# Gated cross-attention: the epilogue's residual add shared between GpSimd and VectorE, the 0.5 folded into the projection weights, start-up and epilogue orders rearranged

A Trainium2 kernel in raw Bass, reviewed for correctness before it was run.

## The reference

~~~python
import numpy as np
import jax
import jax.numpy as jnp
def _softmax(x, axis=-1):
    return jax.nn.softmax(x, axis=axis)
def _gelu(x):
    return jax.nn.gelu(x, approximate=True)
def _silu(x):
    return jax.nn.silu(x)
def _sigmoid(x):
    return jax.nn.sigmoid(x)
def _layernorm(x, axis=-1, eps=1e-05):
    m = jnp.mean(x, axis=axis, keepdims=True)
    v = jnp.var(x, axis=axis, keepdims=True)
    return (x - m) / jnp.sqrt(v + eps)
def _scatter_add(tgt, idx, src, axis=0):
    return tgt.at[idx].add(src)
def _segment_sum(src, seg, n):
    return jax.ops.segment_sum(src, seg, n)
kernel_name = 'mk_xattn_seq_d1_seqx_r4_6d6ed5'
def setup_inputs(seed: int=0):
    np.random.seed(seed)
    _w = jnp.asarray
    def _rec_inputs():
        import jax
        import jax.numpy as jnp
        _rk = jax.random.key(seed)
        x = -0.000125 + 0.9999 * jax.random.normal(jax.random.fold_in(_rk, 1), (4, 512, 512), jnp.float32)
        _lenS = 512 - jax.random.randint(jax.random.fold_in(_rk, 7), (4,), 0, max(1, 512 // 4) + 1, jnp.int32)
        _lenS2 = 512 - jax.random.randint(jax.random.fold_in(_rk, 8), (4,), 0, max(1, 512 // 4) + 1, jnp.int32)
        _ctx_1024P = jax.random.normal(jax.random.fold_in(_rk, 11), (4, 16, 256), jnp.float32)
        _ctx_1024c = jax.random.dirichlet(jax.random.fold_in(_rk, 511), 0.3 * jnp.ones((16,), jnp.float32), (4, 512))
        _ctx_1024t = jnp.einsum('bsk,bkd->bsd', _ctx_1024c, _ctx_1024P)
        _ctx_1024t = _ctx_1024t * jax.lax.rsqrt(jnp.mean(jnp.square(_ctx_1024t)) + 1e-12) * 0.953939
        ctx_1024 = 4.13588e-05 + 0.999923 * (_ctx_1024t + 0.3 * jax.random.normal(jax.random.fold_in(_rk, 611), (4, 512, 256), jnp.float32))
        return (x, ctx_1024)
    x, ctx_1024 = _rec_inputs()
    def _L0_xattn_setup():
        import jax, jax.numpy as jnp
        import numpy as np
        EPS = 1e-06
        def _rmsnorm(x, w):
            var = jnp.mean(jnp.square(x), axis=-1, keepdims=True)
            return x * jax.lax.rsqrt(var + EPS) * w
        key = jax.random.key(seed)
        ks = jax.random.split(key, 6)
        B, N, M = (4, 1024, 512)
        d_model, memory_dim = (512, 256)
        hidden_states = jax.random.normal(ks[0], (B, N, d_model), dtype=jnp.float32)
        memory = jax.random.normal(ks[1], (B, M, memory_dim), dtype=jnp.float32)
        W_mem = jax.random.normal(ks[2], (d_model, memory_dim), dtype=jnp.float32) / np.sqrt(memory_dim)
        W_gate = jax.random.normal(ks[3], (d_model, 2 * d_model), dtype=jnp.float32) / np.sqrt(2 * d_model)
        b_gate = jax.random.normal(ks[4], (d_model,), dtype=jnp.float32) * 0.01
        norm_w = jnp.ones((d_model,), dtype=jnp.float32)
        return {'hidden_states': hidden_states, 'memory': memory, 'W_mem': W_mem, 'W_gate': W_gate, 'b_gate': b_gate, 'norm_w': norm_w}
    _L0_xattn_all = _L0_xattn_setup()
    _L0_xattn_in = {k: v for k, v in _L0_xattn_all.items() if k in ('W_mem', 'W_gate', 'b_gate', 'norm_w')}
    del _L0_xattn_all
    return {'x': x, 'ctx_1024': ctx_1024, 'L0_xattn_W_mem': _L0_xattn_in['W_mem'], 'L0_xattn_W_gate': _L0_xattn_in['W_gate'], 'L0_xattn_b_gate': _L0_xattn_in['b_gate'], 'L0_xattn_norm_w': _L0_xattn_in['norm_w']}
def reference(x, ctx_1024, L0_xattn_W_mem, L0_xattn_W_gate, L0_xattn_b_gate, L0_xattn_norm_w):
    import jax
    import jax.numpy as jnp
    def _L0_xattn_ref(hidden_states, memory, W_mem, W_gate, b_gate, norm_w):
        import jax, jax.numpy as jnp
        import numpy as np
        EPS = 1e-06
        def _rmsnorm(x, w):
            var = jnp.mean(jnp.square(x), axis=-1, keepdims=True)
            return x * jax.lax.rsqrt(var + EPS) * w
        D = hidden_states.shape[-1]
        memory_proj = jnp.einsum('bme,de->bmd', memory, W_mem)
        scores = jnp.einsum('bnd,bmd->bnm', hidden_states, memory_proj) / jnp.sqrt(jnp.float32(D))
        attn = jax.nn.softmax(scores, axis=-1)
        memory_context = jnp.einsum('bnm,bmd->bnd', attn, memory_proj)
        gate_input = jnp.concatenate([hidden_states, memory_context], axis=-1)
        gate = jax.nn.sigmoid(jnp.einsum('bnf,df->bnd', gate_input, W_gate) + b_gate)
        fused = hidden_states + gate * memory_context
        return _rmsnorm(fused, norm_w)
    x = _L0_xattn_ref(x, ctx_1024, L0_xattn_W_mem, L0_xattn_W_gate, L0_xattn_b_gate, L0_xattn_norm_w)
    return x
_drawn_inputs = setup_inputs
def setup_inputs(seed=0):
    import zlib
    import numpy as np
    out = dict(_drawn_inputs(seed))
    spreads = {'L0_xattn_norm_w': (1.0, 0.2)}
    factors = {'L0_xattn_b_gate': 50.787}
    for name, (base, spread) in spreads.items():
        noise = np.random.default_rng([zlib.crc32(name.encode()), seed]).standard_normal(out[name].shape)
        drawn = base * np.exp(spread * noise) if base else spread * noise
        out[name] = jnp.asarray(drawn.astype(out[name].dtype))
    for name, factor in factors.items():
        out[name] = (out[name] * factor).astype(out[name].dtype)
    return out
~~~

## The kernel before

This version passed the check below.

~~~python
from contextlib import ExitStack
import concourse.bass as bass
from concourse import mybir
F32 = mybir.dt.float32
F32R = mybir.dt.float32r
BF16 = mybir.dt.bfloat16
ALU = mybir.AluOpType
ACT = mybir.ActivationFunctionType
AX = mybir.AxisListType
P = 128
EPS = 1e-6
def bass_gated_cross_attention(
    nc: bass.Bass,
    x: bass.AP,
    x_t: bass.AP,
    ctx: bass.AP,
    ctx_t: bass.AP,
    w_mem: bass.AP,
    w_mem_t: bass.AP,
    w_gate_t: bass.AP,
    b_gate: bass.AP,
    norm_w: bass.AP,
    out: bass.AP,
):
    B, N, D = x.shape
    M = ctx_t.shape[3]
    E = w_mem.shape[2]
    KD, KE, KM, TN = D // P, E // P, M // P, N // P
    SCALE = float(D) ** -0.5
    PIECES = [(n, slice(0, D)) for n in range(TN - 1)] + [(TN - 1, slice(0, D // 2)), (TN - 1, slice(D // 2, D))]
    NP = len(PIECES)
    assert N == 512 and M == 512 and D == 512 and KE == 2 and TN == 4 and KM == 4
    with ExitStack() as stack:
        def sb(name, shape, dt=F32):
            return stack.enter_context(nc.sbuf_tensor(name, shape, dt))
        def sem(name):
            return stack.enter_context(nc.semaphore(name))
        def hi_lo(name, shape):
            return sb(name + "_hi", shape, F32R), sb(name + "_lo", shape, F32R)
        xt_raw = sb("xt_raw", [P, KD, N])
        ctxt_raw = sb("ctxt_raw", [P, KE, M])
        ctx_raw = sb("ctx_raw", [P, KM, E])
        wm_raw = sb("wm_raw", [P, KD, E])
        wmt_raw = sb("wmt_raw", [P, KE, D])
        wgt_raw = sb("wgt_raw", [P, 2 * KD, D])
        rows = sb("rows", [P, TN, D])
        bias = sb("bias", [P, D])
        normw = sb("normw", [P, D])
        xt_hi, xt_lo = hi_lo("xt", [P, KD, N])
        ctxt_hi, ctxt_lo = hi_lo("ctxt", [P, KE, M])
        ctx_hi, ctx_lo = hi_lo("ctx", [P, KM, E])
        wm_hi, wm_lo = hi_lo("wm", [P, KD, E])
        wmt_hi, wmt_lo = hi_lo("wmt", [P, KE, D])
        wg1_hi, wg1_lo = hi_lo("wg1", [P, KD, D])
        wg2_hi, wg2_lo = hi_lo("wg2", [P, KD, D])
        wgm_hi, wgm_lo = hi_lo("wgm", [P, KE, D])
        xw_hi, xw_lo = hi_lo("xw", [P, KE, N])
        pt_hi, pt_lo = hi_lo("pt", [P, KM, N])
        ct_hi, ct_lo = hi_lo("ct", [P, KE, N])
        prob = sb("prob", [P, TN, M])
        neg_max = sb("neg_max", [P, TN])
        row_sum = sb("row_sum", [P, TN])
        inv_sum = sb("inv_sum", [P, TN])
        z = sb("z", [P, 2, D])
        v = sb("v", [P, 2, D])
        mean_sq = sb("mean_sq", [P, NP])
        mean_eps = sb("mean_eps", [P, NP])
        rstd = sb("rstd", [P, TN])
        minus_half = sb("minus_half", [P, 1])
        eps = sb("eps", [P, 1])
        ident = sb("ident", [P, P])
        warm = sb("warm", [P, 512], BF16)
        gate = [stack.enter_context(nc.psum_tensor(f"gate{n}", [P, D], F32)) for n in range(TN)]
        work = [stack.enter_context(nc.psum_tensor(f"work{n}", [P, 512], F32)) for n in range(4)]
        xw_bank = [work[0], work[1]]
        tile_bank = [work[2], work[3], work[0], work[1]]
        ct_bank = [work[2], work[3]]
        wgm_bank = [work[0], work[1]]
        context_bank = [work[0], work[1], work[2], work[3], work[1]]
        wm_loaded = [sem(f"wm_loaded{i}") for i in range(3)]
        xt0_loaded = [sem(f"xt0_loaded{k}") for k in range(KD)]
        wgt_loaded = [sem(f"wgt_loaded{i}") for i in range(4)]
        ctxt_loaded = sem("ctxt_loaded")
        ctx_loaded = sem("ctx_loaded")
        wmt_loaded = sem("wmt_loaded")
        xt_loaded = sem("xt_loaded")
        x_loaded = sem("x_loaded")
        bias_loaded = sem("bias_loaded")
        normw_loaded = sem("normw_loaded")
        wm_hi_done = sem("wm_hi_done")
        wm_ready = sem("wm_ready")
        xt_hi_done = sem("xt_hi_done")
        xt_ready = sem("xt_ready")
        wg1_hi_done = sem("wg1_hi_done")
        wg1_ready = sem("wg1_ready")
        ctxt_hi_done = sem("ctxt_hi_done")
        ctxt_ready = sem("ctxt_ready")
        ctx_ready = sem("ctx_ready")
        wmt_ready = sem("wmt_ready")
        wg2_ready = sem("wg2_ready")
        ctx_hi_done = sem("ctx_hi_done")
        wg2_hi_done = sem("wg2_hi_done")
        wmt_hi_done = sem("wmt_hi_done")
        xt_used = sem("xt_used")
        xw_done = sem("xw_done")
        xw_hi_done = sem("xw_hi_done")
        xw_ready = sem("xw_ready")
        scores_done = sem("scores_done")
        max_done = sem("max_done")
        exp_done = sem("exp_done")
        inv_done = sem("inv_done")
        prob_ready = sem("prob_ready")
        pt_done = sem("pt_done")
        pt_hi_done = sem("pt_hi_done")
        pt_ready = sem("pt_ready")
        ct_done = sem("ct_done")
        ct_hi_done = sem("ct_hi_done")
        ct_ready = sem("ct_ready")
        wgm_done = sem("wgm_done")
        wgm_hi_done = sem("wgm_hi_done")
        wgm_ready = sem("wgm_ready")
        gate_done = sem("gate_done")
        context_done = sem("context_done")
        z_done = sem("z_done")
        tanh_done = sem("tanh_done")
        v_done = sem("v_done")
        fused_done = sem("fused_done")
        mean_done = sem("mean_done")
        eps_done = sem("eps_done")
        rstd_done = sem("rstd_done")
        rows_done = sem("rows_done")
        stored = [sem(f"stored{i}") for i in range(NP)]
        zero_done = sem("zero_done")
        ident_done = sem("ident_done")
        warm_done = sem("warm_done")
        consts_done = sem("consts_done")
        WARM_UP = 8
        WM_LOADS = [slice(0, 1), slice(1, 2), slice(2, 4)]
        block = stack.enter_context(nc.Block())
        @block.sync
        def _(sp):
            for i, ks in enumerate(WM_LOADS):
                sp.dma_start(wm_raw[:, ks, :], w_mem[:, ks, :]).then_inc(wm_loaded[i], 16)
                for k in range(ks.start, ks.stop):
                    sp.dma_start(xt_raw[:, k, :], x_t[0, :, k, :]).then_inc(xt0_loaded[k], 16)
            for i in range(2):
                ks = slice(2 * i, 2 * i + 2)
                sp.dma_start(wgt_raw[:, ks, :], w_gate_t[:, ks, :]).then_inc(wgt_loaded[i], 16)
            sp.dma_start(ctxt_raw[:, :, :], ctx_t[0]).then_inc(ctxt_loaded, 16)
            sp.dma_start(ctx_raw[:, :, :], ctx[0]).then_inc(ctx_loaded, 16)
            for i in range(2, 4):
                ks = slice(2 * i, 2 * i + 2)
                sp.dma_start(wgt_raw[:, ks, :], w_gate_t[:, ks, :]).then_inc(wgt_loaded[i], 16)
            sp.dma_start(wmt_raw[:, :, :], w_mem_t).then_inc(wmt_loaded, 16)
            sp.dma_start(bias[:, :], b_gate.partition_broadcast(P)).then_inc(bias_loaded, 16)
            sp.dma_start(rows[:, :, :], x[0].rearrange("(t p) d -> p t d", p=P)).then_inc(x_loaded, 16)
            sp.dma_start(normw[:, :], norm_w.partition_broadcast(P)).then_inc(normw_loaded, 16)
            def store_rows(b):
                for i, (n, cols) in enumerate(PIECES):
                    sp.wait_ge(rows_done, NP * b + i + 1)
                    sp.dma_start(out[b, n * P:(n + 1) * P, cols], rows[:, n, cols]).then_inc(stored[i], 16)
            with sp.Fori(0, B - 1) as b:
                sp.wait_ge(xt_ready, KD * (b + 1))
                sp.dma_start(xt_raw[:, :, :], x_t[b + 1]).then_inc(xt_loaded, 16)
                sp.wait_ge(ctxt_ready, KE * (b + 1))
                sp.dma_start(ctxt_raw[:, :, :], ctx_t[b + 1]).then_inc(ctxt_loaded, 16)
                sp.wait_ge(ctx_ready, KM * (b + 1))
                sp.dma_start(ctx_raw[:, :, :], ctx[b + 1]).then_inc(ctx_loaded, 16)
                store_rows(b)
                for i in range(NP):
                    sp.wait_ge(stored[i], 16 * (b + 1))
                sp.dma_start(rows[:, :, :], x[b + 1].rearrange("(t p) d -> p t d", p=P))\
                    .then_inc(x_loaded, 16)
            store_rows(B - 1)
            for i in range(NP):
                sp.wait_ge(stored[i], 16 * B)
        @block.gpsimd
        def _(pool):
            nc.gpsimd.memset(ident[:, :], 0.0).then_inc(zero_done, 1)
            nc.gpsimd.memset(minus_half[:, :], -0.5).then_inc(consts_done, 1)
            nc.gpsimd.memset(eps[:, :], EPS).then_inc(consts_done, 1)
            pool.wait_ge(zero_done, 1)
            nc.gpsimd.affine_select(out=ident[:, :], in_=ident[:, :], compare_op=ALU.not_equal, fill=1.0,
                                    base=0, pattern=[[-1, P]], channel_multiplier=1).then_inc(ident_done, 1)
            def remainder(lo, raw, hi, ready, slices):
                nc.gpsimd.tensor_tensor(lo, raw, hi.bitcast(F32), ALU.subtract).then_inc(ready, slices)
            def remainders_of_ctx(b):
                for i in range(2):
                    ks = slice(2 * i, 2 * i + 2)
                    pool.wait_ge(ctx_hi_done, 2 * b + i + 1)
                    remainder(ctx_lo[:, ks, :], ctx_raw[:, ks, :], ctx_hi[:, ks, :], ctx_ready, 2)
            def remainders_of_ctxt(b):
                for e in range(KE):
                    pool.wait_ge(ctxt_hi_done, KE * b + e + 1)
                    remainder(ctxt_lo[:, e, :], ctxt_raw[:, e, :], ctxt_hi[:, e, :], ctxt_ready, 1)
            def inverse_rms(b):
                for i, (n, cols) in enumerate(PIECES):
                    before = eps[:, :] if cols.start == 0 else mean_eps[:, i - 1:i]
                    pool.wait_ge(mean_done, NP * b + i + 1)
                    if cols.start > 0:
                        pool.wait_ge(eps_done, NP * b + i)
                    nc.gpsimd.tensor_tensor(mean_eps[:, i:i + 1], mean_sq[:, i:i + 1], before, ALU.add)\
                        .then_inc(eps_done, 1)
                    if cols.stop == D:
                        pool.wait_ge(eps_done, NP * b + i + 1)
                        nc.gpsimd.tensor_tensor(rstd[:, n:n + 1], mean_eps[:, i:i + 1], minus_half[:, :],
                                                ALU.pow).then_inc(rstd_done, 1)
            remainders_of_ctxt(0)
            for k in range(KD):
                pool.wait_ge(wg2_hi_done, k + 1)
                remainder(wg2_lo[:, k, :], wgt_raw[:, KD + k, :], wg2_hi[:, k, :], wg2_ready, 1)
            remainders_of_ctx(0)
            for e in range(KE):
                pool.wait_ge(wmt_hi_done, e + 1)
                remainder(wmt_lo[:, e, :], wmt_raw[:, e, :], wmt_hi[:, e, :], wmt_ready, 1)
            pool.wait_ge(consts_done, 2)
            with pool.Fori(1, B) as b:
                remainders_of_ctxt(b)
                for k in range(KD):
                    pool.wait_ge(xt_hi_done, KD * b + k + 1)
                    remainder(xt_lo[:, k, :], xt_raw[:, k, :], xt_hi[:, k, :], xt_ready, 1)
                remainders_of_ctx(b)
                inverse_rms(b - 1)
            inverse_rms(B - 1)
        @block.scalar
        def _(act):
            for k in range(KD):
                act.wait_ge(wm_loaded[min(k, 2)], 16)
                nc.scalar.activation(wm_hi[:, k, :], wm_raw[:, k, :], ACT.Copy).then_inc(wm_hi_done, 1)
                act.wait_ge(xt0_loaded[k], 16)
                nc.scalar.activation(xt_hi[:, k, :], xt_raw[:, k, :], ACT.Copy).then_inc(xt_hi_done, 1)
            for k in range(KD):
                act.wait_ge(wgt_loaded[k // 2], 16)
                nc.scalar.activation(wg1_hi[:, k, :], wgt_raw[:, k, :], ACT.Copy).then_inc(wg1_hi_done, 1)
            act.wait_ge(ctxt_loaded, 16)
            for e in range(KE):
                nc.scalar.activation(ctxt_hi[:, e, :], ctxt_raw[:, e, :], ACT.Copy).then_inc(ctxt_hi_done, 1)
            def ctx_first_parts(b):
                act.wait_ge(ctx_loaded, 16 * (b + 1))
                for i in range(2):
                    ks = slice(2 * i, 2 * i + 2)
                    nc.scalar.activation(ctx_hi[:, ks, :], ctx_raw[:, ks, :], ACT.Copy).then_inc(ctx_hi_done, 1)
            def next_operands(b):
                act.wait_ge(ctxt_loaded, 16 * (b + 1))
                act.wait_ge(scores_done, TN * b)
                for e in range(KE):
                    nc.scalar.activation(ctxt_hi[:, e, :], ctxt_raw[:, e, :], ACT.Copy)\
                        .then_inc(ctxt_hi_done, 1)
                act.wait_ge(xt_loaded, 16 * b)
                act.wait_ge(xt_used, b)
                for k in range(KD):
                    nc.scalar.activation(xt_hi[:, k, :], xt_raw[:, k, :], ACT.Copy).then_inc(xt_hi_done, 1)
            def tanh(b, n):
                act.wait_ge(z_done, TN * b + n + 1)
                nc.scalar.activation(z[:, n % 2, :], z[:, n % 2, :], ACT.Tanh, scale=0.5)\
                    .then_inc(tanh_done, 1)
            def square(b, i):
                n, cols = PIECES[i]
                act.wait_ge(fused_done, NP * b + i + 1)
                nc.scalar.activation(v[:, n % 2, cols], rows[:, n, cols], ACT.Square, scale=SCALE,
                                     accum_out=mean_sq[:, i:i + 1]).then_inc(mean_done, 1)
            def softmax(b, first):
                for e in range(KE):
                    act.wait_ge(xw_done, KE * b + e + 1)
                    nc.scalar.activation(xw_hi[:, e, :], xw_bank[e][:, :], ACT.Copy, scale=SCALE)\
                        .then_inc(xw_hi_done, 1)
                for n in range(TN):
                    act.wait_ge(max_done, TN * b + n + 1)
                    nc.scalar.activation(prob[:, n, :], tile_bank[n][:, :], ACT.Exp, bias=neg_max[:, n:n + 1],
                                         accum_out=row_sum[:, n:n + 1]).then_inc(exp_done, 1)
                    if first:
                        act.wait_ge(wgt_loaded[2 + n // 2], 16)
                        nc.scalar.activation(wg2_hi[:, n, :], wgt_raw[:, KD + n, :], ACT.Copy)\
                            .then_inc(wg2_hi_done, 1)
                for n in range(TN):
                    act.wait_ge(pt_done, TN * b + n + 1)
                    nc.scalar.activation(pt_hi[:, :, n * P:(n + 1) * P],
                                         tile_bank[n][:, :].rearrange("p (m j) -> p m j", j=P), ACT.Copy)\
                        .then_inc(pt_hi_done, 1)
                if first:
                    act.wait_ge(wmt_loaded, 16)
                    for e in range(KE):
                        nc.scalar.activation(wmt_hi[:, e, :], wmt_raw[:, e, :], ACT.Copy)\
                            .then_inc(wmt_hi_done, 1)
            def c_first_parts(b):
                for e in range(KE):
                    act.wait_ge(ct_done, KE * b + e + 1)
                    nc.scalar.activation(ct_hi[:, e, :], ct_bank[e][:, :], ACT.Copy).then_inc(ct_hi_done, 1)
            def epilogue(b):
                tanh(b, 0)
                tanh(b, 1)
                square(b, 0)
                square(b, 1)
                tanh(b, 2)
                square(b, 2)
                tanh(b, 3)
                square(b, 3)
                square(b, 4)
            ctx_first_parts(0)
            softmax(0, True)
            with act.Fori(1, B) as b:
                next_operands(b)
                c_first_parts(b - 1)
                ctx_first_parts(b)
                epilogue(b - 1)
                softmax(b, False)
            c_first_parts(B - 1)
            epilogue(B - 1)
        @block.tensor
        def _(pe):
            def product(bank, w_hi, w_lo, m_hi, m_lo, start, stop):
                nc.tensor.matmul(bank, w_hi, m_hi, start=start, stop=False)
                nc.tensor.matmul(bank, w_hi, m_lo, start=False, stop=False)
                return nc.tensor.matmul(bank, w_lo, m_hi, start=False, stop=stop)
            def xw_part(e, k):
                es = slice(e * P, (e + 1) * P)
                return product(xw_bank[e][:, :], wm_hi[:, k, es], wm_lo[:, k, es],
                               xt_hi[:, k, :], xt_lo[:, k, :], k == 0, k == KD - 1)
            def first_xw():
                for k in range(KD):
                    pe.wait_ge(wm_hi_done, k + 1)
                    pe.wait_ge(xt_hi_done, k + 1)
                    for e in range(KE):
                        es = slice(e * P, (e + 1) * P)
                        nc.tensor.matmul(xw_bank[e][:, :], wm_hi[:, k, es], xt_hi[:, k, :],
                                         start=k == 0, stop=False)
                    pe.wait_ge(wm_ready, k + 1)
                    for e in range(KE):
                        es = slice(e * P, (e + 1) * P)
                        nc.tensor.matmul(xw_bank[e][:, :], wm_lo[:, k, es], xt_hi[:, k, :],
                                         start=False, stop=False)
                    pe.wait_ge(xt_ready, k + 1)
                    for e in range(KE):
                        es = slice(e * P, (e + 1) * P)
                        last = nc.tensor.matmul(xw_bank[e][:, :], wm_hi[:, k, es], xt_lo[:, k, :],
                                                start=False, stop=k == KD - 1)
                        if k == KD - 1:
                            last.then_inc(xw_done, 1)
            def xw(b):
                pe.wait_ge(xt_ready, KD * (b + 1))
                for e in range(KE):
                    pe.wait_ge(v_done, NP * (b - 1) + (1 if e == 0 else NP))
                    for k in range(KD):
                        last = xw_part(e, k)
                    last.then_inc(xw_done, 1)
            def gate_x(b, n, first):
                ns = slice(n * P, (n + 1) * P)
                if not first:
                    pe.wait_ge(z_done, TN * (b - 1) + n + 1)
                for k in range(KD):
                    if first and n == 0:
                        pe.wait_ge(wg1_ready, k + 1)
                    last = product(gate[n][:, :], xt_hi[:, k, ns], xt_lo[:, k, ns],
                                   wg1_hi[:, k, :], wg1_lo[:, k, :], k == 0, False)
                if n == TN - 1:
                    last.then_inc(xt_used, 1)
            def scores(b, n, first):
                ns = slice(n * P, (n + 1) * P)
                if n == 0:
                    pe.wait_ge(xw_ready, KE * (b + 1))
                    pe.wait_ge(ctxt_ready, KE * (b + 1))
                if n < 2 and not first:
                    pe.wait_ge(v_done, NP * (b - 1) + n + 3)
                for e in range(KE):
                    last = product(tile_bank[n][:, :], xw_hi[:, e, ns], xw_lo[:, e, ns],
                                   ctxt_hi[:, e, :], ctxt_lo[:, e, :], e == 0, e == KE - 1)
                last.then_inc(scores_done, 1)
            def transposes(b, n):
                pe.wait_ge(prob_ready, TN * b + n + 1)
                for m in range(KM):
                    ms = slice(m * P, (m + 1) * P)
                    last = nc.tensor.transpose(tile_bank[n][:, ms], prob[:, n, ms], ident[:, :])
                last.then_inc(pt_done, 1)
            def attend_ctx(b, first):
                pe.wait_ge(pt_ready, TN * (b + 1))
                pe.wait_ge(ctx_ready, KM * (b + 1))
                for e in range(KE):
                    es = slice(e * P, (e + 1) * P)
                    for m in range(KM):
                        last = product(ct_bank[e][:, :], ctx_hi[:, m, es], ctx_lo[:, m, es],
                                       pt_hi[:, m, :], pt_lo[:, m, :], m == 0, m == KM - 1)
                    last.then_inc(ct_done, 1)
            def gate_weights():
                for e in range(KE):
                    es = slice(e * P, (e + 1) * P)
                    for k in range(KD):
                        if e == 0:
                            pe.wait_ge(wg2_ready, k + 1)
                        last = product(wgm_bank[e][:, :], wm_hi[:, k, es], wm_lo[:, k, es],
                                       wg2_hi[:, k, :], wg2_lo[:, k, :], k == 0, k == KD - 1)
                    last.then_inc(wgm_done, 1)
            def gate_c(b, n, e, first):
                ns = slice(n * P, (n + 1) * P)
                if n == 0:
                    pe.wait_ge(ct_ready, KE * b + e + 1)
                    if first:
                        pe.wait_ge(wgm_ready, e + 1)
                last = product(gate[n][:, :], ct_hi[:, e, ns], ct_lo[:, e, ns],
                               wgm_hi[:, e, :], wgm_lo[:, e, :], False, e == KE - 1)
                if e == KE - 1:
                    last.then_inc(gate_done, 1)
            def context(b, i, e, first):
                n, cols = PIECES[i]
                ns = slice(n * P, (n + 1) * P)
                if first and i == 0:
                    pe.wait_ge(wmt_ready, e + 1)
                if first and i == 1 and e == 0:
                    pe.wait_ge(wgm_ready, KE)
                if i == NP - 1 and e == 0:
                    pe.wait_ge(v_done, NP * b + 2)
                last = product(context_bank[i][:, cols], ct_hi[:, e, ns], ct_lo[:, e, ns],
                               wmt_hi[:, e, cols], wmt_lo[:, e, cols], e == 0, e == KE - 1)
                if e == KE - 1:
                    last.then_inc(context_done, 1)
            def batch(b, first):
                gate_x(b, 0, first)
                if first:
                    gate_x(b, 1, first)
                for n in range(TN):
                    scores(b, n, first)
                if not first:
                    gate_x(b, 1, first)
                    transposes(b, 0)
                    transposes(b, 1)
                    gate_x(b, 2, first)
                else:
                    gate_x(b, 2, first)
                    pe.wait_ge(ident_done, 1)
                    transposes(b, 0)
                    transposes(b, 1)
                transposes(b, 2)
                transposes(b, 3)
                gate_x(b, 3, first)
                attend_ctx(b, first)
                if first:
                    gate_weights()
                gate_c(b, 0, 0, first)
                context(b, 0, 0, first)
                gate_c(b, 1, 0, first)
                gate_c(b, 0, 1, first)
                context(b, 0, 1, first)
                gate_c(b, 1, 1, first)
                context(b, 1, 0, first)
                context(b, 1, 1, first)
                for n in range(2, TN):
                    for e in range(KE):
                        gate_c(b, n, e, first)
                    for i in range(NP):
                        if PIECES[i][0] == n:
                            for e in range(KE):
                                context(b, i, e, first)
            pe.wait_ge(warm_done, 1)
            for _ in range(WARM_UP):
                nc.tensor.matmul(gate[TN - 1][:, :], warm[:, 0:P], warm[:, :], start=True, stop=True)
            first_xw()
            batch(0, True)
            with pe.Fori(1, B) as b:
                xw(b)
                batch(b, False)
        @block.vector
        def _(dve):
            def remainder(lo, whole, hi, done):
                nc.vector.tensor_tensor(lo, whole, hi.bitcast(F32), ALU.subtract).then_inc(done, 1)
            nc.vector.memset(warm[:, :], 0.0).then_inc(warm_done, 1)
            for k in range(KD):
                dve.wait_ge(wm_hi_done, k + 1)
                remainder(wm_lo[:, k, :], wm_raw[:, k, :], wm_hi[:, k, :], wm_ready)
                dve.wait_ge(xt_hi_done, k + 1)
                remainder(xt_lo[:, k, :], xt_raw[:, k, :], xt_hi[:, k, :], xt_ready)
            for k in range(KD):
                dve.wait_ge(wg1_hi_done, k + 1)
                remainder(wg1_lo[:, k, :], wgt_raw[:, k, :], wg1_hi[:, k, :], wg1_ready)
            def row_max(b, n):
                dve.wait_ge(scores_done, TN * b + n + 1)
                nc.vector.tensor_reduce(neg_max[:, n:n + 1], tile_bank[n][:, :], AX.X, ALU.max, negate=True)\
                    .then_inc(max_done, 1)
            def normalise(b, n):
                dve.wait_ge(exp_done, TN * b + n + 1)
                nc.vector.reciprocal(inv_sum[:, n:n + 1], row_sum[:, n:n + 1]).then_inc(inv_done, 1)
                dve.wait_ge(inv_done, TN * b + n + 1)
                nc.vector.tensor_scalar(prob[:, n, :], prob[:, n, :], inv_sum[:, n:n + 1], None, ALU.mult)\
                    .then_inc(prob_ready, 1)
            def gate_sum(b, n):
                dve.wait_ge(gate_done, TN * b + n + 1)
                nc.vector.tensor_tensor(z[:, n % 2, :], gate[n][:, :], bias[:, :], ALU.add).then_inc(z_done, 1)
            def gated_context(b, i):
                n, cols = PIECES[i]
                dve.wait_ge(tanh_done, TN * b + n + 1)
                dve.wait_ge(context_done, NP * b + i + 1)
                nc.vector.scalar_tensor_tensor(out=v[:, n % 2, cols], in0=z[:, n % 2, cols], scalar=1.0,
                                               in1=context_bank[i][:, cols], op0=ALU.add, op1=ALU.mult)\
                    .then_inc(v_done, 1)
            def fuse(b, i):
                n, cols = PIECES[i]
                if i == 0:
                    dve.wait_ge(x_loaded, 16 * (b + 1))
                dve.wait_ge(v_done, NP * b + i + 1)
                nc.vector.scalar_tensor_tensor(out=rows[:, n, cols], in0=v[:, n % 2, cols], scalar=0.5,
                                               in1=rows[:, n, cols], op0=ALU.mult, op1=ALU.add)\
                    .then_inc(fused_done, 1)
            def scaled_rows(b, i):
                n, cols = PIECES[i]
                dve.wait_ge(rstd_done, TN * b + n + 1)
                nc.vector.scalar_tensor_tensor(out=rows[:, n, cols], in0=rows[:, n, cols],
                                               scalar=rstd[:, n:n + 1], in1=normw[:, cols],
                                               op0=ALU.mult, op1=ALU.mult).then_inc(rows_done, 1)
            def attend(b, first):
                for e in range(KE):
                    dve.wait_ge(xw_hi_done, KE * b + e + 1)
                    nc.vector.scalar_tensor_tensor(out=xw_lo[:, e, :], in0=xw_bank[e][:, :], scalar=SCALE,
                                                   in1=xw_hi[:, e, :].bitcast(F32), op0=ALU.mult,
                                                   op1=ALU.subtract).then_inc(xw_ready, 1)
                row_max(b, 0)
                for n in range(1, TN):
                    row_max(b, n)
                    normalise(b, n - 1)
                normalise(b, TN - 1)
                for n in range(TN):
                    dve.wait_ge(pt_hi_done, TN * b + n + 1)
                    ns = slice(n * P, (n + 1) * P)
                    remainder(pt_lo[:, :, ns], tile_bank[n][:, :].rearrange("p (m j) -> p m j", j=P),
                              pt_hi[:, :, ns], pt_ready)
                for e in range(KE):
                    dve.wait_ge(ct_hi_done, KE * b + e + 1)
                    remainder(ct_lo[:, e, :], ct_bank[e][:, :], ct_hi[:, e, :], ct_ready)
                if first:
                    for e in range(KE):
                        dve.wait_ge(wgm_done, e + 1)
                        nc.vector.tensor_copy(wgm_hi[:, e, :], wgm_bank[e][:, :]).then_inc(wgm_hi_done, 1)
                        dve.wait_ge(wgm_hi_done, e + 1)
                        remainder(wgm_lo[:, e, :], wgm_bank[e][:, :], wgm_hi[:, e, :], wgm_ready)
                    dve.wait_ge(bias_loaded, 16)
                    dve.wait_ge(normw_loaded, 16)
                gate_sum(b, 0)
                gate_sum(b, 1)
                gated_context(b, 0)
                fuse(b, 0)
                gated_context(b, 1)
                fuse(b, 1)
                gate_sum(b, 2)
                gated_context(b, 2)
                scaled_rows(b, 0)
                fuse(b, 2)
                gate_sum(b, 3)
                gated_context(b, 3)
                gated_context(b, 4)
                fuse(b, 3)
                fuse(b, 4)
                for i in range(1, NP):
                    scaled_rows(b, i)
            attend(0, True)
            with dve.Fori(1, B) as b:
                attend(b, False)
def kernel(x, ctx_1024, L0_xattn_W_mem, L0_xattn_W_gate, L0_xattn_b_gate, L0_xattn_norm_w):
    import numpy as _np
    import concourse.bacc as _bacc
    from concourse import mybir as _mybir
    from concourse.bass_utils import run_bass_kernel_spmd as _run
    x, ctx, w_mem, w_gate = (_np.asarray(a) for a in (x, ctx_1024, L0_xattn_W_mem, L0_xattn_W_gate))
    def over_partitions(a):
        return _np.ascontiguousarray(a.reshape(*a.shape[:-2], -1, 128, a.shape[-1]).swapaxes(-3, -2))
    arrays = {
        "x_dram": _np.ascontiguousarray(x),
        "x_t_dram": over_partitions(x.swapaxes(1, 2)),
        "ctx_dram": over_partitions(ctx),
        "ctx_t_dram": over_partitions(ctx.swapaxes(1, 2)),
        "w_mem_dram": over_partitions(w_mem),
        "w_mem_t_dram": over_partitions(w_mem.T),
        "w_gate_t_dram": over_partitions(w_gate.T),
        "b_gate_dram": _np.ascontiguousarray(L0_xattn_b_gate),
        "norm_w_dram": _np.ascontiguousarray(L0_xattn_norm_w),
    }
    nc = _bacc.Bacc("TRN2", target_bir_lowering=False, num_devices=1)
    args = [nc.dram_tensor(n, a.shape, _mybir.dt.from_np(a.dtype), kind="ExternalInput").ap()
            for n, a in arrays.items()]
    args.append(nc.dram_tensor("out_dram", x.shape, _mybir.dt.float32, kind="ExternalOutput").ap())
    bass_gated_cross_attention(nc, *args)
    r = _run(nc, [arrays], core_ids=[0])
    return r.results[0]["out_dram"]
~~~

## The change

The change takes load off VectorE in the epilogue by giving the residual add of the first two row pieces to GpSimd. To make that add a plain `tensor_tensor`, the sigmoid's factor 0.5 moves into `wmt_hi` and `wmt_lo`, and the `wmt` remainder moves to VectorE. The ScalarE and VectorE epilogue orders are interleaved anew so that tanh, squares and gate sums overlap better. At the start, x is loaded and split before the memory weights, with one more warm-up matmul.

~~~diff
--- before.py
+++ after.py
@@ -28,8 +28,10 @@
     KD, KE, KM, TN = D // P, E // P, M // P, N // P
     SCALE = float(D) ** -0.5
     PIECES = [(n, slice(0, D)) for n in range(TN - 1)] + [(TN - 1, slice(0, D // 2)), (TN - 1, slice(D // 2, D))]
     NP = len(PIECES)
+    POOL_FUSED = 2
+    DVE_FUSED = NP - POOL_FUSED
     assert N == 512 and M == 512 and D == 512 and KE == 2 and TN == 4 and KM == 4
     with ExitStack() as stack:
         def sb(name, shape, dt=F32):
             return stack.enter_context(nc.sbuf_tensor(name, shape, dt))
@@ -123,8 +125,9 @@
         context_done = sem("context_done")
         z_done = sem("z_done")
         tanh_done = sem("tanh_done")
         v_done = sem("v_done")
+        pool_fused_done = sem("pool_fused_done")
         fused_done = sem("fused_done")
         mean_done = sem("mean_done")
         eps_done = sem("eps_done")
         rstd_done = sem("rstd_done")
@@ -133,17 +136,17 @@
         zero_done = sem("zero_done")
         ident_done = sem("ident_done")
         warm_done = sem("warm_done")
         consts_done = sem("consts_done")
-        WARM_UP = 8
+        WARM_UP = 9
         WM_LOADS = [slice(0, 1), slice(1, 2), slice(2, 4)]
         block = stack.enter_context(nc.Block())
         @block.sync
         def _(sp):
             for i, ks in enumerate(WM_LOADS):
-                sp.dma_start(wm_raw[:, ks, :], w_mem[:, ks, :]).then_inc(wm_loaded[i], 16)
                 for k in range(ks.start, ks.stop):
                     sp.dma_start(xt_raw[:, k, :], x_t[0, :, k, :]).then_inc(xt0_loaded[k], 16)
+                sp.dma_start(wm_raw[:, ks, :], w_mem[:, ks, :]).then_inc(wm_loaded[i], 16)
             for i in range(2):
                 ks = slice(2 * i, 2 * i + 2)
                 sp.dma_start(wgt_raw[:, ks, :], w_gate_t[:, ks, :]).then_inc(wgt_loaded[i], 16)
             sp.dma_start(ctxt_raw[:, :, :], ctx_t[0]).then_inc(ctxt_loaded, 16)
@@ -192,10 +195,20 @@
             def remainders_of_ctxt(b):
                 for e in range(KE):
                     pool.wait_ge(ctxt_hi_done, KE * b + e + 1)
                     remainder(ctxt_lo[:, e, :], ctxt_raw[:, e, :], ctxt_hi[:, e, :], ctxt_ready, 1)
-            def inverse_rms(b):
+            def fuse(b, i):
+                n, cols = PIECES[i]
+                if i == 0:
+                    pool.wait_ge(x_loaded, 16 * (b + 1))
+                pool.wait_ge(v_done, NP * b + i + 1)
+                nc.gpsimd.tensor_tensor(rows[:, n, cols], v[:, n % 2, cols], rows[:, n, cols], ALU.add)\
+                    .then_inc(pool_fused_done, 1)
+            def finish_rows(b):
+                fuse(b, 0)
                 for i, (n, cols) in enumerate(PIECES):
+                    if i + 1 < POOL_FUSED:
+                        fuse(b, i + 1)
                     before = eps[:, :] if cols.start == 0 else mean_eps[:, i - 1:i]
                     pool.wait_ge(mean_done, NP * b + i + 1)
                     if cols.start > 0:
                         pool.wait_ge(eps_done, NP * b + i)
@@ -209,27 +222,24 @@
             for k in range(KD):
                 pool.wait_ge(wg2_hi_done, k + 1)
                 remainder(wg2_lo[:, k, :], wgt_raw[:, KD + k, :], wg2_hi[:, k, :], wg2_ready, 1)
             remainders_of_ctx(0)
-            for e in range(KE):
-                pool.wait_ge(wmt_hi_done, e + 1)
-                remainder(wmt_lo[:, e, :], wmt_raw[:, e, :], wmt_hi[:, e, :], wmt_ready, 1)
             pool.wait_ge(consts_done, 2)
             with pool.Fori(1, B) as b:
                 remainders_of_ctxt(b)
                 for k in range(KD):
                     pool.wait_ge(xt_hi_done, KD * b + k + 1)
                     remainder(xt_lo[:, k, :], xt_raw[:, k, :], xt_hi[:, k, :], xt_ready, 1)
                 remainders_of_ctx(b)
-                inverse_rms(b - 1)
-            inverse_rms(B - 1)
+                finish_rows(b - 1)
+            finish_rows(B - 1)
         @block.scalar
         def _(act):
             for k in range(KD):
+                act.wait_ge(xt0_loaded[k], 16)
+                nc.scalar.activation(xt_hi[:, k, :], xt_raw[:, k, :], ACT.Copy).then_inc(xt_hi_done, 1)
                 act.wait_ge(wm_loaded[min(k, 2)], 16)
                 nc.scalar.activation(wm_hi[:, k, :], wm_raw[:, k, :], ACT.Copy).then_inc(wm_hi_done, 1)
-                act.wait_ge(xt0_loaded[k], 16)
-                nc.scalar.activation(xt_hi[:, k, :], xt_raw[:, k, :], ACT.Copy).then_inc(xt_hi_done, 1)
             for k in range(KD):
                 act.wait_ge(wgt_loaded[k // 2], 16)
                 nc.scalar.activation(wg1_hi[:, k, :], wgt_raw[:, k, :], ACT.Copy).then_inc(wg1_hi_done, 1)
             act.wait_ge(ctxt_loaded, 16)
@@ -255,9 +265,12 @@
                 nc.scalar.activation(z[:, n % 2, :], z[:, n % 2, :], ACT.Tanh, scale=0.5)\
                     .then_inc(tanh_done, 1)
             def square(b, i):
                 n, cols = PIECES[i]
-                act.wait_ge(fused_done, NP * b + i + 1)
+                if i < POOL_FUSED:
+                    act.wait_ge(pool_fused_done, POOL_FUSED * b + i + 1)
+                else:
+                    act.wait_ge(fused_done, DVE_FUSED * b + i - POOL_FUSED + 1)
                 nc.scalar.activation(v[:, n % 2, cols], rows[:, n, cols], ACT.Square, scale=SCALE,
                                      accum_out=mean_sq[:, i:i + 1]).then_inc(mean_done, 1)
             def softmax(b, first):
                 for e in range(KE):
@@ -279,9 +292,9 @@
                         .then_inc(pt_hi_done, 1)
                 if first:
                     act.wait_ge(wmt_loaded, 16)
                     for e in range(KE):
-                        nc.scalar.activation(wmt_hi[:, e, :], wmt_raw[:, e, :], ACT.Copy)\
+                        nc.scalar.activation(wmt_hi[:, e, :], wmt_raw[:, e, :], ACT.Copy, scale=0.5)\
                             .then_inc(wmt_hi_done, 1)
             def c_first_parts(b):
                 for e in range(KE):
                     act.wait_ge(ct_done, KE * b + e + 1)
@@ -289,12 +302,12 @@
             def epilogue(b):
                 tanh(b, 0)
                 tanh(b, 1)
                 square(b, 0)
+                tanh(b, 2)
                 square(b, 1)
-                tanh(b, 2)
+                tanh(b, 3)
                 square(b, 2)
-                tanh(b, 3)
                 square(b, 3)
                 square(b, 4)
             ctx_first_parts(0)
             softmax(0, True)
@@ -323,17 +336,17 @@
                     for e in range(KE):
                         es = slice(e * P, (e + 1) * P)
                         nc.tensor.matmul(xw_bank[e][:, :], wm_hi[:, k, es], xt_hi[:, k, :],
                                          start=k == 0, stop=False)
+                    pe.wait_ge(xt_ready, k + 1)
+                    for e in range(KE):
+                        es = slice(e * P, (e + 1) * P)
+                        nc.tensor.matmul(xw_bank[e][:, :], wm_hi[:, k, es], xt_lo[:, k, :],
+                                         start=False, stop=False)
                     pe.wait_ge(wm_ready, k + 1)
                     for e in range(KE):
                         es = slice(e * P, (e + 1) * P)
-                        nc.tensor.matmul(xw_bank[e][:, :], wm_lo[:, k, es], xt_hi[:, k, :],
-                                         start=False, stop=False)
-                    pe.wait_ge(xt_ready, k + 1)
-                    for e in range(KE):
-                        es = slice(e * P, (e + 1) * P)
-                        last = nc.tensor.matmul(xw_bank[e][:, :], wm_hi[:, k, es], xt_lo[:, k, :],
+                        last = nc.tensor.matmul(xw_bank[e][:, :], wm_lo[:, k, es], xt_hi[:, k, :],
                                                 start=False, stop=k == KD - 1)
                         if k == KD - 1:
                             last.then_inc(xw_done, 1)
             def xw(b):
@@ -462,12 +475,12 @@
             def remainder(lo, whole, hi, done):
                 nc.vector.tensor_tensor(lo, whole, hi.bitcast(F32), ALU.subtract).then_inc(done, 1)
             nc.vector.memset(warm[:, :], 0.0).then_inc(warm_done, 1)
             for k in range(KD):
+                dve.wait_ge(xt_hi_done, k + 1)
+                remainder(xt_lo[:, k, :], xt_raw[:, k, :], xt_hi[:, k, :], xt_ready)
                 dve.wait_ge(wm_hi_done, k + 1)
                 remainder(wm_lo[:, k, :], wm_raw[:, k, :], wm_hi[:, k, :], wm_ready)
-                dve.wait_ge(xt_hi_done, k + 1)
-                remainder(xt_lo[:, k, :], xt_raw[:, k, :], xt_hi[:, k, :], xt_ready)
             for k in range(KD):
                 dve.wait_ge(wg1_hi_done, k + 1)
                 remainder(wg1_lo[:, k, :], wgt_raw[:, k, :], wg1_hi[:, k, :], wg1_ready)
             def row_max(b, n):
@@ -491,13 +504,12 @@
                                                in1=context_bank[i][:, cols], op0=ALU.add, op1=ALU.mult)\
                     .then_inc(v_done, 1)
             def fuse(b, i):
                 n, cols = PIECES[i]
-                if i == 0:
+                if i == POOL_FUSED:
                     dve.wait_ge(x_loaded, 16 * (b + 1))
                 dve.wait_ge(v_done, NP * b + i + 1)
-                nc.vector.scalar_tensor_tensor(out=rows[:, n, cols], in0=v[:, n % 2, cols], scalar=0.5,
-                                               in1=rows[:, n, cols], op0=ALU.mult, op1=ALU.add)\
+                nc.vector.tensor_tensor(rows[:, n, cols], v[:, n % 2, cols], rows[:, n, cols], ALU.add)\
                     .then_inc(fused_done, 1)
             def scaled_rows(b, i):
                 n, cols = PIECES[i]
                 dve.wait_ge(rstd_done, TN * b + n + 1)
@@ -519,8 +531,14 @@
                     dve.wait_ge(pt_hi_done, TN * b + n + 1)
                     ns = slice(n * P, (n + 1) * P)
                     remainder(pt_lo[:, :, ns], tile_bank[n][:, :].rearrange("p (m j) -> p m j", j=P),
                               pt_hi[:, :, ns], pt_ready)
+                if first:
+                    for e in range(KE):
+                        dve.wait_ge(wmt_hi_done, e + 1)
+                        nc.vector.scalar_tensor_tensor(out=wmt_lo[:, e, :], in0=wmt_raw[:, e, :], scalar=0.5,
+                                                       in1=wmt_hi[:, e, :].bitcast(F32), op0=ALU.mult,
+                                                       op1=ALU.subtract).then_inc(wmt_ready, 1)
                 for e in range(KE):
                     dve.wait_ge(ct_hi_done, KE * b + e + 1)
                     remainder(ct_lo[:, e, :], ct_bank[e][:, :], ct_hi[:, e, :], ct_ready)
                 if first:
@@ -531,18 +549,16 @@
                         remainder(wgm_lo[:, e, :], wgm_bank[e][:, :], wgm_hi[:, e, :], wgm_ready)
                     dve.wait_ge(bias_loaded, 16)
                     dve.wait_ge(normw_loaded, 16)
                 gate_sum(b, 0)
+                gated_context(b, 0)
                 gate_sum(b, 1)
-                gated_context(b, 0)
-                fuse(b, 0)
                 gated_context(b, 1)
-                fuse(b, 1)
                 gate_sum(b, 2)
+                scaled_rows(b, 0)
                 gated_context(b, 2)
-                scaled_rows(b, 0)
+                gate_sum(b, 3)
                 fuse(b, 2)
-                gate_sum(b, 3)
                 gated_context(b, 3)
                 gated_context(b, 4)
                 fuse(b, 3)
                 fuse(b, 4)
~~~

## The check

The check is the build for the chip, then a run in the instruction-level simulator with its race detector on. The run must end, and the outputs must be finite and agree with the reference within bounds. The ways it can end:

A. it passes
B. a data race: two accesses to the same memory (SBUF, PSUM or DRAM) that nothing orders, a PSUM bank conflict among them
C. a semaphore race: a wait that different increments can meet, or an increment or clear that is not ordered with a wait and can change what the wait sees
D. deadlock or hang: instructions wait on each other for ever, whether the build finds the cycle, the simulator stops, or the run times out
E. NaN or inf turns up in an output or on the way
F. wrong values: finite, but they differ from the reference by more than the check allows
G. a read of memory that was never written or still holds another tile's data, or an access out of bounds
H. the build refuses the kernel: no space, an operand or instruction that the hardware rules do not allow, or a check of the builder such as low-precision accumulation
I. the chip stops the program with an error

## The review, before the run

**z, two slots (least trusted).** `gate_sum(b, 2)` overwrites `z[:, 0]`, which `gated_context(b, 0)` reads. The old order had `fuse(b, 0)` and its `v_done` wait on VectorE between them; now there is no direct wait.
- A chain remains. `gate_sum(1)` is issued after `gated_context(0)`, `tanh(1)` waits for `z_done` 4b+2, and `gated_context(1)` waits for `tanh_done` 4b+2. All of this precedes `gate_sum(2)`.
- The chain needs a later VectorE completion to cover an earlier VectorE instruction. The passing version already relied on that form on ScalarE: `square(0)` writes `v[:, 0]`, and only the following `tanh(2)` ordered it before `gated_context(2)`.
- `gate_sum(3)` into `z[:, 1]` follows `scaled_rows(0)`. Its `rstd_done` comes from GpSimd after `fuse(1)`, which waited for `v_done` 5b+2.
- Next-batch reuse is covered by the `v_done` waits in `fuse(2)`, `fuse(3)` and `fuse(4)`.

**v, two slots.** `square(0)` waits for `pool_fused_done` 2b+1 before overwriting what GpSimd read. `tanh(2)` follows `square(0)`, and `gated_context(2)` waits for `tanh_done` 4b+3. Slot 1 works alike: `square(1)`, `tanh(3)`, then `gated_context(3)` and `(4)` at 4b+4. In the next batch, `tanh(b+1, 0)` follows every square of batch b.

**rows.** GpSimd waits for `x_loaded` 16(b+1) before piece 0, and VectorE before piece 2. `scaled_rows(0)` comes before VectorE's own wait, but it is ordered through GpSimd's fuse, the square, `mean_done` and `rstd_done`. The next load waits for all `stored`, which follow all `rows_done`.

**Counts.**
- GpSimd increments `pool_fused_done` twice a batch; the waits are 2b+1 and 2b+2.
- VectorE increments `fused_done` three times; the waits for pieces 2, 3 and 4 are 3b+1, 3b+2 and 3b+3.
- `v_done` still rises in piece order, five a batch. The PE waits in `xw`, `scores` and the fifth `context` piece therefore keep their meaning.
- `wmt_ready` gets two increments, now from VectorE, for waits 1 and 2.

**Progress.** GpSimd runs `fuse(1)` before the first inverse RMS, so `scaled_rows(0)` depends on `gated_context(1)`, which is already earlier on VectorE.
- `tanh(2)` needs `gate_sum(2)`, placed before `scaled_rows(0)`. `square(0)` needs only GpSimd's `fuse(0)`.
- `tanh(3)` needs `gate_sum(3)`, placed before `gated_context(3)`.
- The fifth context piece waits for `v_done` 5b+2, which no later VectorE work blocks.
- `wmt_hi` follows the `pt_hi` copies on ScalarE. VectorE waits for it only after the `pt_lo` remainders and before `ct_lo`, so no cycle forms.
- GpSimd finishes the next batch's ctxt, xt and ctx remainders before `finish_rows(b - 1)`. SP issues those loads before `store_rows(b - 1)`.

**Small buffers.** `mean_sq`, `mean_eps` and `rstd` are rewritten only after the chain through `v_done`, `pool_fused_done` and `mean_done`. That chain lies behind the previous batch's `rstd_done` waits.

**Start-up.** Each k has its own `xt0_loaded`. PE waits for `xt_ready` before using `xt_lo` and for `wm_ready` before `wm_lo`. The `start` and `stop` flags stay on the first and last matmul of each bank. The ninth warm-up matmul writes `gate[3]`, which `gate_x` later restarts.

**PSUM.** Bank assignments are unchanged. Each context bank is released by the same `v_done` value as before.

**Numerics.** `wmt_hi` is the rounded 0.5·W and `wmt_lo` is 0.5·W − `wmt_hi`, so context is halved once. Then v = (1 + tanh(z/2))·0.5·context, and `fuse` adds it to x, which equals the reference. `wmt` is used nowhere else; the gate path uses `wm` and `wgm`.

**Build rules.** The GpSimd add has SBUF operands only, in fp32. The `wmt_lo` instruction has the form already used for `xw_lo`. One more semaphore and no more SBUF are used.

A 91%, B 4%, C 1%, D 1.5%, E 0.3%, F 1%, G 0.3%, H 0.7%, I 0.2%.

Forecast: A

## The result

The version passed the check.

## Which parts matter

Each of these was run through the same check:

- the change without its part at lines 327 to 469 (from `pe.wait_ge(wm_ready, k + 1)`) of the kernel before: passed the check

## Why

The version passed. One variant was run as well. The explanation below otherwise rests on reading the code, and every slip named in it is not run.

**Slot 0 of `z`.** `gated_context(b, 0)` reads it and `gate_sum(b, 2)` overwrites it. `gate_sum(b, 1)` is issued after that read, and `tanh(1)` waits for its increment (`z_done` 4b+2). `gated_context(1)` waits for the answer with `dve.wait_ge(tanh_done, TN * b + n + 1)`, and `gate_sum(2)` comes after it. The chain counts a later VectorE completion as covering an earlier VectorE read. Whether the detector needed that chain, or accepts program order for this pair on one engine, the evidence does not settle.

**Slot 1 of `z`.** `gate_sum(3)` follows `scaled_rows(0)`, whose `rstd_done` comes from GpSimd after `fuse(1)`. That fuse waited for `v_done` 5b+2, which is `gated_context(1)` itself.

**The slots of `v`.** `square(0)` and `square(1)` each overwrite what GpSimd has read, and wait first:

`act.wait_ge(pool_fused_done, POOL_FUSED * b + i + 1)`

For slot 0, `scaled_rows(0)` now stands before `gated_context(2)`, and its wait reaches back through `rstd_done` and `mean_done` to `square(0)`. For slot 1, `tanh(3)` follows `square(1)` on ScalarE, and `gated_context(3)` waits for that tanh. With `tanh(3)` ahead of `square(1)`, `square(1)` and `gated_context(3)` could both write `v[:, 1]` with nothing between them.

**Counts.** GpSimd raises `pool_fused_done` twice a batch and VectorE raises `fused_done` three times. The wait `DVE_FUSED * b + i - POOL_FUSED + 1` gives 1, 2 and 3 in batch 0. Had the old `NP * b + i + 1` stayed, `square(3)` would wait for 4 where batch 0 gives only 3. VectorE would then stand in `scaled_rows` of piece 3, waiting for an `rstd_done` that needs `square(3)`, and the kernel would hang.

**Progress.** GpSimd runs `fuse(1)` before the first `rstd_done`. VectorE has `gated_context(1)` ahead of `scaled_rows(0)`. In the opposite order VectorE would wait in `scaled_rows(0)` for GpSimd, while GpSimd waited in `fuse(1)` for the `gated_context(1)` behind it.

**The factor 0.5.** ScalarE writes `wmt_hi` with `scale=0.5`, and VectorE forms 0.5·`wmt_raw` − `wmt_hi`. Halving an fp32 number is exact as long as the half is still a normal number, so the split keeps its quality. A plain `raw − hi` remainder would make the two parts add up to about the whole weight, and the context would come out about twice too large.

**Start-up.** The variant left out lines 327 to 469. That returns the order of the two low products in `first_xw` and the order of the VectorE remainders to the old ones, while SP and ScalarE stay x first. It passed, so those two reorderings decide nothing here. This fits the code: `wm_ready` and `xt_ready` are separate semaphores, each low product waits for its own, and in either order the last matmul carries `stop` and the `xw_done` increment.

No run takes out the GpSimd adds, the folded factor or the epilogue order one at a time.

## On a chip

The orders of `z` slot 0 and `v` slot 1 count on one instruction's completion to cover an earlier one on the same engine. The Trainium skill's page "VectorE: DVE Perf Modes" says the next operation waits for the pipe to empty, that one which is not held starts earlier, and that this is no fence for a read after a write; it does not speak of a write after a read, which is the case in `z`. The order of `v` slot 1 rests on ScalarE. Nothing shown reports a run of this kernel on a chip.

## The review in hindsight

The forecast was right. The review's main step was to see that moving `fuse(b, 0)` off VectorE took away a `v_done` wait that had ordered `z[:, 0]`, and to find the replacement through `z_done` and `tanh_done`. The review also checked that form against one the passing version already used: `square(0)`, then `tanh(2)`, then `gated_context(2)`. The counts of two and three fuses a batch and the progress check answered the suspicion of a hang.

For slot 0 of `v` it gave the path of `tanh(2)` following `square(0)`, which holds; the new order also gives a firmer path that it did not name. `scaled_rows(0)` now stands ahead of `gated_context(2)` and waits for `rstd_done`, which depends on `square(0)` itself. Within a batch, slot 1 of `v` still depends on ScalarE's order, through `tanh(3)` following `square(1)`.

## What to carry to other kernels

When work moves from one engine to another, list the waits that go with it, and for each buffer they also ordered, find the path that remains. Where different increments of two engines could meet one wait, give each engine its own semaphore, count its increments per trip, and rewrite every wait to that count. When a factor is folded into a weight split into high and low parts, check that both parts carry it. Where each operand has its own ready semaphore, as in `first_xw` here, the order of the accumulating products need not follow the load order, but check that the first matmul issued into each bank still carries `start`, that the last carries `stop` and the increment, and that each product waits for its own operands; the variant shown, which swaps the two low products and the VectorE remainders, passed.
